# A change to a kernel

A Trainium2 kernel in raw Bass. Each change is traced through the code before it is run; then its result is given, and at the end why.

## The inputs

The reference program's inputs, by name, type and shape:

~~~text
x: float32 [4, 1024, 256]
ctx_1024: float32 [4, 77, 256]
L0_xattn_Wq: float32 [256, 1024]
L0_xattn_bq: float32 [1024]
L0_xattn_Wk: float32 [256, 1024]
L0_xattn_bk: float32 [1024]
L0_xattn_Wv: float32 [256, 1024]
L0_xattn_bv: float32 [1024]
L0_xattn_Wo: float32 [1024, 256]
L0_xattn_bo: float32 [256]
L0_xattn_gamma: float32 [256]
L0_xattn_beta: float32 [256]
L0_ffn_Wg: float32 [256, 32]
L0_ffn_W1: float32 [32, 256, 128]
L0_ffn_W2: float32 [32, 128, 256]
L0_ffn_W3: float32 [32, 256, 128]
L0_ffn_Ws1: float32 [256, 256]
L0_ffn_Ws2: float32 [256, 256]
L0_ffn_Ws3: float32 [256, 256]
~~~

## The kernel

This version passes the check below. Parts that the changes do not touch are left out, as marked.

~~~python
from contextlib import ExitStack
import concourse.bass as bass
from concourse import mybir
F32 = mybir.dt.float32
BF16 = mybir.dt.bfloat16
U8 = mybir.dt.uint8
I32 = mybir.dt.int32
U32 = mybir.dt.uint32
ALU = mybir.AluOpType
ACT = mybir.ActivationFunctionType
AX = mybir.AxisListType.X
P = 128
# ... lines 13 to 16 left out
def attention_moe_kernel(nc, x, ctx, Wq, bq, Wk, bk, Wv, bv, Wo, bo, gamma, beta,
                         Wg, W1, W2, W3, Ws1, Ws2, Ws3, out):
    B, S, D = x.shape
    SK = ctx.shape[1]
    HD = Wq.shape[1]
    DH = 64
    NH = HD // DH
    E, _, H = W1.shape
    HS = Ws1.shape[1]
    TOPK = 4
    EPS_LN, EPS_ATT = 1e-5, 1e-3
    T = B * S
    KC = D // P
# ... lines 30 to 36 left out
    TG = 4
    GT = TG * P
    NT = T // P
    NG = NT // TG
    CAP = 4 * T * TOPK // E
    REG = CAP + P
# ... lines 43 to 47 left out
    BLOCKS = -(-((T * TOPK + E * (P - 1)) // P) // NX) * NX
# ... lines 49 to 51 left out
    PACK = 4
# ... lines 53 to 57 left out
    MID = NG // 2
    RING = 4
    assert BLOCKS % PE_TURN == 0 and PE_TURN % NX == 0 and BLOCKS % ACT_TURN == 0 and LAG <= PACK and E <= 256
    assert YPAIRS == NT * GT and NG == 2 * B and KC == 2 and HS == 2 * P and H == P and SB == 3 and BLOCKS <= 2 * P and TG * D == E * E and P % E == 0 and E & (E - 1) == 0
# ... lines 62 to 64 left out
    xn2T_d = nc.dram_tensor("xn2T_d", [NG, P, KC * GT], F32, kind="Internal").ap()
    x2_d = nc.dram_tensor("x2_d", [T, D], F32, kind="Internal").ap()
    y_d = nc.dram_tensor("y_d", [YROWS, D], F32, kind="Internal").ap()
    with ExitStack() as stack:
        def sb(name, shape, dt=F32, scope=stack):
            return scope.enter_context(nc.sbuf_tensor(name, shape, dt))
        def sem(name):
            return stack.enter_context(nc.semaphore(name))
        big = sb("big", [P, E * EW])
        ew = big[:, :].rearrange("p (e n) -> p e n", e=E)
        a_at = EARLY * EW
        AVO = KC * HK + CK * D
        avo = big[:, a_at:a_at + B * AVO].rearrange("p (b n) -> p b n", b=B)
        A = avo[:, :, 0:KC * HK].rearrange("p b (k n) -> p k b n", k=KC)
        VO = avo[:, :, KC * HK:AVO].rearrange("p b (c n) -> p b c n", c=CK)
        MIDDLE = (a_at + (B - 1) * AVO) // EW
        wq_sb = big[:, 0:KC * HD].rearrange("p (k n) -> p k n", k=KC)
        xs = big[:, KC * HD:KC * HD + TG * D].rearrange("p (t d) -> p t d", t=TG)
        assert KC * HD + TG * D <= a_at and a_at + B * AVO <= E * EW
        ident = sb("ident", [P, P])
        before = sb("before", [P, P], BF16)
        onesb = sb("onesb", [P, P], BF16)
        iota_e = sb("iota_e", [P, E])
        region = sb("region", [P, E])
        region0 = sb("region0", [P, E])
        trash_p = sb("trash_p", [P, 1])
        block_i = sb("block_i", [P, 2])
        block_m = sb("block_m", [P, 2], I32)
        block_e = sb("block_e", [P, 2], I32)
        ln1 = sb("ln1", [P, NT, 2])
        ln1g = sb("ln1g", [P, 2, TG, 2])
        wg = sb("wg", [P, KC, E])
        ws13 = sb("ws13", [P, KC, 2 * HS])
        ws2 = sb("ws2", [P, KC, D])
        gamma_b = sb("gamma_b", [P, D])
        beta_b = sb("beta_b", [P, D])
        zero = sb("zero", [P, D])
        filler = sb("filler", [P, ROW])
# ... lines 103 to 108 stand in the diff
        wk_sb = sb("wk_sb", [P, KC, HD], scope=p0)
        wv_sb = sb("wv_sb", [P, KC, HD], scope=p0)
        wo_sb = sb("wo_sb", [P, HP, D], scope=p0)
        NB = 3 * HP + KC
        bias_rows = sb("bias_rows", [NB, P], scope=p0)
        biasT = sb("biasT", [P, NB], scope=p0)
        bo_h = sb("bo_h", [P, KC], scope=p0)
        bq_d = sb("bq_d", [P, HP], scope=p0)
        wq_sum = sb("wq_sum", [P, HP], scope=p0)
        wq_shift = sb("wq_shift", [P, HP], scope=p0)
        wqT = sb("wqT", [P, HP, D], scope=p0)
        kT = sb("kT", [P, HP, BK], scope=p0)
        vT = sb("vT", [P, HP, BK], scope=p0)
        voT = sb("voT", [P, B, HKP], scope=p0)
        st1 = sb("st1", [P, NT, 6], scope=p0)
        mv1 = sb("mv1", [P, NT, 2], scope=p0)
        nw1 = sb("nw1", [P, 4, NT], scope=p0)
        p0.close()
        xin = sb("xin", [P, TG, D])
# ... lines 128 to 134 stand in the diff
        count = sb("count", [P, E])
        fill_at = sb("fill_at", [P, E], I32)
        nblk_i = sb("nblk_i", [P, 2, E], I32)
        nblk = sb("nblk", [P, E])
        upto = sb("upto", [P, E, E])
        blocks_upto = sb("blocks_upto", [P, E])
        past = sb("past", [P, 2, E])
        pastn = sb("pastn", [P, 2, E])
        tabw = sb("tabw", [P, 8, 2])
        tabf = sb("tabf", [P, 2, 3])
        tab = sb("tab", [3, BLOCKS], I32)
        tabp = sb("tabp", [3, (PACK + BLOCKS) // PACK], I32)
        p1 = ExitStack()
        xnT = sb("xnT", [P, 2, KC, P], scope=p1)
        nmax = sb("nmax", [P, 2, NH], scope=p1)
        ssum = sb("ssum", [P, 2, NH], scope=p1)
        sinv = sb("sinv", [P, 2, NH], scope=p1)
        res = sb("res", [P, TG, D], scope=p1)
        scaled = sb("scaled", [P, TG, D], scope=p1)
        xres = sb("xres", [P, 2, TG, D], scope=p1)
        x2 = sb("x2", [P, 2, TG, D], scope=p1)
        rows = sb("rows", [P, 2, TG, ROW], scope=p1)
        xn2T = sb("xn2T", [P, KC, GT], scope=p1)
        st2 = sb("st2", [P, TG, 6], scope=p1)
        mv2 = sb("mv2", [P, TG, 2], scope=p1)
        nw2 = sb("nw2", [P, 4, TG], scope=p1)
        st3 = sb("st3", [P, TG, 6], scope=p1)
        mv3 = sb("mv3", [P, TG, 2], scope=p1)
        nw3 = sb("nw3", [P, 4, TG], scope=p1)
        nmr3 = sb("nmr3", [P, TG], scope=p1)
        logits = sb("logits", [P, TG, E], scope=p1)
        lmax = sb("lmax", [P, TG], scope=p1)
        lsum = sb("lsum", [P, TG], scope=p1)
        linv = sb("linv", [P, TG], scope=p1)
        lexp = sb("lexp", [P, TG, E], scope=p1)
        prob = sb("prob", [P, TG, E], scope=p1)
        top = sb("top", [P, TG, 8], scope=p1)
        topi = sb("topi", [P, TG, 8], U32, scope=p1)
        topf = sb("topf", [P, TG, TOPK], scope=p1)
        onehot = sb("onehot", [P, TG, TOPK, E], scope=p1)
        mask = sb("mask", [P, TG, E], BF16, scope=p1)
        gsum = sb("gsum", [P, E], scope=p1)
        pos = sb("pos", [P, TG, E], scope=p1)
        valid = sb("valid", [P, TG, E], scope=p1)
        base_e = sb("base_e", [P, TG, E], scope=p1)
        slot_e = sb("slot_e", [P, TG, E], scope=p1)
        pairs_e = sb("pairs_e", [P, TG, TOPK, E], scope=p1)
        picked = sb("picked", [P, TG, TOPK, E], scope=p1)
        slotf = sb("slotf", [P, TG, TOPK], scope=p1)
        slot = sb("slot", [P, 2, TG, TOPK], U32, scope=p1)
        nupto = scaled[:, :, :].rearrange("p t d -> p (t d)").rearrange("p (e f) -> p e f", e=E)
        p1.close()
        xblk = sb("xblk", [P, NX, ROW])
        xbT = sb("xbT", [P, 2, KC, P])
        eg = sb("eg", [P, 2, H])
        eh = sb("eh", [P, NH4, H])
        ehT = sb("ehT", [P, 2, P])
        eo = sm[:, :, :].rearrange("p i n -> p (i n)")[:, 0:NX * D].rearrange("p (q d) -> p q d", q=NX)
        yrow = sb("yrow", [P, NX], U32)
        base = sb("base", [P, NT, D])
        final_at = RING * TOPK * TG * D
        gate_at = final_at + RING * TG * D
        assert gate_at + 2 * KC * GT <= E * EW
        ysum = big[:, 0:final_at].rearrange("p (i k t d) -> p i k t d", i=RING, k=TOPK, t=TG)
# ... lines 199 to 204 stand in the diff
        def bank(i, n=1):
            return psum[:, i * BANK:(i + n) * BANK]
        scores_ps, pt_ps, o_ps, m_ps = bank(0, 3), bank(3, 3), bank(6), bank(7)
        def head_scores(h0, h1):
            at = h0 // HB * BANK + h0 % HB * SK
            return scores_ps[:, at:at + (h1 - h0) * SK]
        s = {n: sem(n) for n in """consts_raw consts upto_raw upto_ready
            ld_ctx ld_bias ld_wq ld_wk ld_wv ld_wo ld_bc ld_small ld_xs weights ld_base zeroed filled dummy_filled
            p0_psum p0_act p0_dve bo_h_ready bq_ready voT_padded wq_shift_ready wq_shifted
            ln1_stats ln1_aggr ln1_step ln1_ready ln1g_ready pad_ready
            xn_ready xt_psum xnT_sbuf scores_psum nmax_ready exped inverted probs_ready
            pt_psum pT_sbuf out_psum res_ready res_stats mv2_ready scaled_ready ln2_step xb_ready x2_ready
            x2_stats mv3_ready ln3_step nmr3_ready rows_ready xn2T_psum xn2T_sbuf xn2T_stored
            logits_psum logits_sbuf lmax_ready lshifted lexped lsum_ready linv_ready prob_ready top_ready topi_ready
            topf_ready onehot_ready mask_ready gsum_ready earlier_ready prefix_psum pos_sbuf valid_ready base_ready
            slot_e_ready picked_ready slotf_ready slot_ready pairs_e_ready rows_of_y_ready pair_ready weights_ready
            count_psum tab_step fill_ready tab_psum tab_ready
            s_psum s_silu s_gated z_psum z_added
            xbT_psum xbT_sbuf eh_psum eg_ready eh_ready ehT_psum ehT_sbuf yrow_ready eo_psum eo_ready
            ysum_step""".split()}
        ld_xin = [sem(f"ld_xin{t}") for t in range(TG)]
        ld_xres = [sem(f"ld_xres{p}") for p in range(2)]
        lists_ready = [sem(f"lists_ready{p}") for p in range(2)]
        x2_stored = [sem(f"x2_stored{p}") for p in range(2)]
        ld_xg = [sem(f"ld_xg{p}") for p in range(2)]
        ld_x = [sem(f"ld_xblk{i}") for i in range(NX)]
        scattered = [sem(f"scattered{i}") for i in range(NX)]
        ld_x2g = [sem(f"ld_x2g{p}") for p in range(2)]
        base_stored = [sem(f"base_stored{p}") for p in range(2)]
        ld_xg_end = sem("ld_xg_end")
        ld_y = [sem(f"ld_y{p}") for p in range(RING)]
        stored = [sem(f"stored{p}") for p in range(RING)]
        def wait(eng, name, n):
            if not isinstance(n, int) or n > 0:
                eng.wait_ge(s[name] if isinstance(name, str) else name, n)
# ... lines 240 to 251 left out
        def live(j, p):
            return not isinstance(j, int) or 0 <= 2 * j + p < NG
# ... lines 254 to 259 left out
        def phase1(eng, step):
            for g in range(2):
                for t in range(TG):
                    step(0, g, t)
            with eng.Fori(1, NG // 2) as j:
                for p in range(2):
                    for t in range(TG):
                        step(j, p, t)
        def drain(step, first, last):
            for n in range(first, last + 1):
                step(NG // 2, n // TG, n % TG)
# ... lines 271 to 282 left out
        def packed_table(eng, name, row, n):
            words = 1 + n // PACK
            regs = [eng.alloc_register(f"{name}{k}") for k in range(words)]
            def load_turn(i):
                used = words if not isinstance(i, int) or i < BLOCKS // n else 1
                eng.reg_load(regs[:used], tabp[row:row + 1, bass.ds(i * (n // PACK), used)])
# ... lines 289 to 322 left out
        def phase1_over(eng):
            for p in range(2):
                eng.wait_ge(lists_ready[p], 16 * TG * TOPK * NG // 2)
                eng.wait_ge(x2_stored[p], 16 * NG // 2)
            eng.wait_ge(s["xn2T_stored"], 16 * NG)
            eng.wait_ge(s["weights_ready"], NG)
            eng.wait_ge(s["xnT_sbuf"], NT + 1)
        block = stack.enter_context(nc.Block())
        @block.sync
        def _(sp):
# ... lines 333 to 342 left out
            for g in range(NG):
                if g:
                    sp.wait_ge(s["ln1_stats"], g * TG)
                sp.dma_start(xs, xt[g * GT:(g + 1) * GT, :].rearrange("(t p) d -> p t d", p=P)
# ... lines 347 to 352 left out
            def load_x(j, p, t):
                sp.dma_start(xin[:, t, :], xt[bass.ds(wrap(num(j, p, t), NT) * P, P), :]).then_inc(ld_xin[t], 16)
# ... lines 355 to 366 left out
            sp.wait_ge(s["consts"], 1)
            sp.dma_start(lists[DUMMY:DUMMY + P, :], dummy_rows[:, :]).then_inc(s["dummy_filled"], 16)
            phase0_over(sp)
            def step(j, p, t):
                jn, pn = ago(j, p, -1)
                if live(j, p):
                    wait(sp, "xn_ready", num(j, p, t) + 1)
                    load_x(jn, pn, t)
                if live(j, p):
                    sp.dma_start(y_d[bass.ds(num(j, p, t) * GT, GT), :].rearrange("(p r) d -> p r d", p=P),
                                 zero[:, :].unsqueeze(1).to_broadcast([P, TG, D])).then_inc(s["zeroed"], 16)
                if t == 2 and live(j, p):
                    wait(sp, "x2_ready", num(*ago(j, p, 1)) * TG)
                    sp.dma_start(xres[:, p, :, :], xt[bass.ds(num(j, p) * GT, GT), :]
                                 .rearrange("(t p) d -> p t d", p=P)).then_inc(ld_xres[p], 16)
                if t == 3 and live(*ago(j, p, 1)):
                    jh, ph = ago(j, p, 1)
                    wait(sp, "x2_ready", (num(jh, ph) + 1) * TG)
                    sp.dma_start(x2_d[bass.ds(num(jh, ph) * GT, GT), :].rearrange("(t p) d -> p t d", p=P),
                                 x2[:, ph, :, :]).then_inc(x2_stored[ph], 16)
                if t == 1 and live(*ago(j, p, 2)):
                    jh, ph = ago(j, p, 2)
                    wait(sp, "xn2T_sbuf", (num(jh, ph) + 1) * 2)
                    sp.dma_start(xn2T_d[bass.ds(num(jh, ph), 1), :, :].rearrange("o p n -> (o p) n"),
                                 xn2T[:, :, :].rearrange("p k n -> p (k n)")).then_inc(s["xn2T_stored"], 16)
            for p in range(2):
                for t in range(TG):
                    step(0, p, t)
            with sp.Fori(1, NG // 2 - 1) as j:
                for p in range(2):
                    for t in range(TG):
# ... lines 398 to 419 stand in the diff
            for t in range(TG):
                sp.wait_ge(ld_xin[t], 16 * (NG + 1))
# ... lines 422 to 438 stand in the diff
                sp.reg_load(fill_from, fill_at[0:1, e:e + E // 4])
# ... lines 440 to 448 stand in the diff
            first_row = [sp.alloc_register(f"first_row{q}") for q in range(NX)]
            def load_turn(i):
                sp.reg_load(first_row, tab[0:1, bass.ds(i * NX, NX)])
                for q in range(NX):
                    at = sp.snap(first_row[q], min_val=0, max_val=DUMMY)
                    wait(sp, "eo_ready", (i - 1) * NX + (q + 1))
# ... lines 455 to 461 stand in the diff
                sp.wait_ge(base_stored[p], 16 * MID // 2)
            for g in range(MID, NG):
                sp.dma_start(xg_end[g - MID], xn2T_d[g:g + 1, :, :].rearrange("o p (k n) -> (o p) k n", k=KC)
                             ).then_inc(ld_xg_end, 16)
            with sp.Fori(1, NG + 1) as i:
                load_turn(i)
                sp.dma_start(base[:, bass.ds((i - 1) * TG, TG), :], x2_d[bass.ds((i - 1) * GT, GT), :]
                             .rearrange("(t p) d -> p t d", p=P)).then_inc(s["ld_base"], 16)
            with sp.Fori(NG + 1, TURNS) as i:
                load_turn(i)
            sp.wait_ge(s["eo_psum"], BLOCKS)
            for q in range(NX):
                sp.wait_ge(scattered[q], 16 * TURNS)
            def load_y(g):
                wait(sp, "ysum_step", (g - RING + 1) * TOPK)
                for k in range(TOPK):
                    sp.dma_start(ysum[:, g % RING, k, :, :], y_d[g * GT + k * T:(g + 1) * GT + k * T, :]
                                 .rearrange("(t p) d -> p t d", p=P)).then_inc(ld_y[g % RING], 16)
            def store_final(g):
                wait(sp, "ysum_step", (g + 1) * TOPK)
                sp.dma_start(ot[g * GT:(g + 1) * GT, :].rearrange("(t p) d -> p t d", p=P), final[:, g % RING, :, :]
                             ).then_inc(stored[g % RING], 16)
            for g in range(RING):
                load_y(g)
            for g in range(NG):
                if g + RING < NG:
                    load_y(g + RING)
                store_final(g)
            for p in range(RING):
                sp.wait_ge(stored[p], 16 * NG // RING)
        @block.gpsimd
        def _(pool):
            kw = dict(allow_small_or_imprecise_dtypes=True)
            raw = [pool.memset(ident[:, :], 0.0),
                   pool.memset(before[:, :], 1.0),
                   pool.memset(onesb[:, :], 1.0),
                   pool.memset(filler[:, :], 0.0),
                   pool.memset(before_sum[:, :, :], 0.0),
                   pool.iota(iota_e[:, :], [[1, E]], base=0, channel_multiplier=0, **kw),
                   pool.iota(region[:, :], [[REG, E]], base=-TRASH, channel_multiplier=-1, **kw),
                   pool.iota(region0[:, :], [[REG, E]], base=0, channel_multiplier=0, **kw),
                   pool.iota(trash_p[:, :], [[0, 1]], base=TRASH, channel_multiplier=1, **kw),
                   pool.iota(block_m[:, :], [[P, 2]], base=0, channel_multiplier=1),
                   pool.iota(block_i[:, :], [[P, 2]], base=0, channel_multiplier=1, **kw),
                   pool.iota(pair[:, :, :], [[P, TG], [T, TOPK]], base=0, channel_multiplier=1, **kw),
# ... lines 507 to 510 left out
            for rows_sb, at in ((filler, YPAIRS), (dummy_rows, YPAIRS + E * P)):
                pool.iota(rows_sb[:, Y_AT:W_AT], [[P, E]], base=at, channel_multiplier=1, **kw).then_inc(s["consts_raw"], 1)
            pool.affine_select(out=ident[:, :], in_=ident[:, :], compare_op=ALU.not_equal, fill=1.0, base=0,
                               pattern=[[-1, P]], channel_multiplier=1).then_inc(s["consts_raw"], 1)
            pool.affine_select(out=before[:, :], in_=before[:, :], compare_op=ALU.is_gt, fill=0.0, base=0,
# ... lines 516 to 521 left out
            pool.affine_select(out=upto[:, :, :], in_=upto[:, :, :], compare_op=ALU.is_ge, fill=0.0, base=0,
# ... lines 523 to 525 left out
            def step(j, p, t):
# ... lines 527 to 531 left out
                if t == 0 and live(*ago(j, p, 1)):
                    jh, ph = ago(j, p, 1)
                    wait(pool, ld_xres[ph], (jh + 1) * 16)
                    pool.tensor_tensor(xres[:, ph, :, :], xres[:, ph, :, :],
                                       beta_b[:, :].unsqueeze(1).to_broadcast([P, TG, D]), ALU.add
# ... lines 537 to 549 left out
            phase1(pool, step)
            drain(step, 0, 2 * TG - 1)
            pool.wait_ge(s["zeroed"], 16 * NT)
# ... lines 553 to 564 left out
        def p0_copy(eng, dst, src, bias=None):
# ... lines 566 to 571 left out
            return nc.vector.tensor_scalar(dst, src, bias, None, ALU.add)
# ... lines 573 to 598 left out
        def _(act):
# ... lines 600 to 606 left out
            def norm_x(j, p, t):
                wait(act, "ln1g_ready", num(j, p) + 1)
                wait(act, "res_ready", num(j, p, t) + (1 - TG))
                wait(act, ld_xin[t], (num(j, p) + 1) * 16)
                nc.scalar.activation(xn[:, t, :], xin[:, t, :], ACT.Identity, scale=ln1g[:, p, t, 0:1],
# ... lines 612 to 617 left out
            def move_xn2T(jh, ph, half):
                g = num(jh, ph)
                wait(act, "xn2T_stored", g * 16)
                wait(act, "xn2T_psum", g * 2 + (half + 1))
                nc.scalar.activation(xn2T[:, :, half * 2 * P:(half + 1) * 2 * P],
                                     m_ps.rearrange("p (k n) -> p k n", k=KC), ACT.Copy).then_inc(s["xn2T_sbuf"], 1)
# ... lines 624 to 628 left out
            def step(j, p, t):
                jh, ph = ago(j, p, 1)
                j2, p2 = ago(j, p, 2)
                if t == 1 and live(j2, p2):
                    wait(act, "slot_e_ready", num(j2, p2))
                    wait(act, "prefix_psum", num(j2, p2) + 1)
                    nc.scalar.activation(pos[:, :, :].rearrange("p t e -> p (t e)"), m_ps[:, 0:TG * E], ACT.Copy
                                         ).then_inc(s["pos_sbuf"], 1)
# ... lines 637 to 669 left out
                if t == 3 and live(jh, ph):
                    wait(act, "lshifted", num(jh, ph))
                    wait(act, "logits_psum", num(jh, ph) + 1)
                    nc.scalar.activation(logits[:, :, :].rearrange("p t e -> p (t e)"), m_ps[:, 0:TG * E], ACT.Copy
# ... lines 674 to 681 left out
            phase1(act, step)
            drain(step, 0, 1)
            def shared_silu(g, c):
                wait(act, "s_gated", (g - 1) * 2 + (c + 1))
                wait(act, "s_psum", g * 2 + (c + 1))
                nc.scalar.activation((sg if g < MID else sg_end)[:, c, :], bank(c), ACT.Silu).then_inc(s["s_silu"], 1)
            act.wait_ge(s["pt_psum"], NT * 3)
            shared_silu(0, 0)
            shared_silu(0, 1)
            drain(step, 2, TG)
            shared_silu(1, 0)
            drain(step, TG + 1, 2 * TG - 1)
            shared_silu(1, 1)
            for g in range(2, MID):
# ... lines 696 to 712 left out
            for g in range(MID, NG):
                for c in range(KC):
                    shared_silu(g, c)
        def rsqrt(dve, name, base, var, eps, w):
            def after(i):
                dve.wait_ge(s[name], base + i)
            nc.vector.tensor_scalar(w[:, 0, :], var, eps, None, ALU.add).then_inc(s[name], 1)
# ... lines 720 to 723 left out
            nc.vector.tensor_scalar(w[:, 2, :].bitcast(I32), w[:, 1, :].bitcast(I32), -1.0, float(RSQRT_SEED),
                                    ALU.mult, ALU.add).then_inc(s[name], 1)
            for k in range(NEWTON):
# ... lines 727 to 732 left out
                nc.vector.scalar_tensor_tensor(w[:, 2, :], w[:, 1, :], 1.5, w[:, 2, :], ALU.add, ALU.mult
                                               ).then_inc(s[name], 1)
        @block.vector
        def _(dve):
# ... lines 737 to 743 left out
            def shift_wq():
                dve.wait_ge(s["p0_act"], moved_by["act"].index(("wq", HP - 1)) + 1)
                dve.wait_ge(s["bq_ready"], 1)
                nc.vector.scalar_tensor_tensor(wq_shift[:, :], wq_sum[:, :], -1.0 / D, bq_d[:, :], ALU.mult, ALU.add
                                               ).then_inc(s["wq_shift_ready"], 1)
                dve.wait_ge(s["wq_shift_ready"], 1)
                for j in range(HP):
                    nc.vector.tensor_scalar(wqT[:, j, :], wqT[:, j, :], wq_shift[:, j:j + 1], None, ALU.add
# ... lines 752 to 754 left out
            for q in products:
# ... lines 756 to 772 left out
                if q == norm_at:
                    dve.wait_ge(s["ln1_aggr"], NT)
# ... lines 775 to 781 left out
                    nc.vector.tensor_scalar(ln1[:, :, 1], nw1[:, 3, :], 1.0, None, ALU.add).then_inc(s["ln1_ready"], 1)
            def group_ln1(j, p):
                wait(dve, "xn_ready", (num(j, p) - 1) * TG)
                nc.vector.tensor_scalar(ln1g[:, p, :, :], ln1[:, bass.ds(wrap(num(j, p), NG) * TG, TG), :], 1.0, None, ALU.mult
# ... lines 786 to 805 left out
            def third_norm(jh, ph):
# ... lines 807 to 809 left out
                for t in range(TG):
                    wait(dve, "scaled_ready", g * TG + (t + 1))
                    wait(dve, x2_stored[ph], jh * 16)
                    wait(dve, "rows_ready", (g - 1) * TG)
                    nc.vector.scalar_tensor_tensor(x2[:, ph, t, :], scaled[:, t, :], nw2[:, 2, t:t + 1],
                                                   xres[:, ph, t, :], ALU.mult, ALU.add).then_inc(s["x2_ready"], 1)
# ... lines 816 to 836 left out
            def choose(jh, ph):
                g = num(jh, ph)
                wait(dve, "lexped", g + 1)
                nc.vector.tensor_reduce(lsum[:, :], lexp[:, :, :], AX, ALU.add).then_inc(s["lsum_ready"], 1)
# ... lines 841 to 859 left out
                with nc.allow_low_precision(reason="sums of at most one 1"):
                    nc.vector.tensor_reduce(mask[:, :, :], onehot[:, :, :, :].rearrange("p t k e -> p t e k"), AX,
                                            ALU.add).then_inc(s["mask_ready"], 1)
                wait(dve, "mask_ready", g + 1)
                nc.vector.tensor_reduce(gsum[:, :], mask[:, :, :].rearrange("p t e -> p e t"), AX, ALU.add
# ... lines 865 to 872 left out
                nc.vector.tensor_tensor(before_sum[:, 1 - ph, :], before_sum[:, ph, :], gsum[:, :], ALU.add
                                        ).then_inc(s["earlier_ready"], 1)
                wait(dve, "pairs_e_ready", g + 1)
                nc.vector.tensor_scalar(pair[:, :, :], pair[:, :, :], float(GT), None, ALU.add).then_inc(s["pair_ready"], 1)
                wait(dve, lists_ready[ph], jh * (16 * TG * TOPK))
                with nc.allow_low_precision(reason="whole numbers, sums of one of them and zeros"):
                    nc.vector.tensor_reduce(rows[:, ph, :, Y_AT:W_AT],
                                            pairs_e[:, :, :, :].rearrange("p t k e -> p t e k"), AX, ALU.add
# ... lines 881 to 883 left out
            def place(jh, ph):
                g = num(jh, ph)
                wait(dve, "pos_sbuf", g + 1)
                nc.vector.tensor_scalar(valid[:, :, :], pos[:, :, :], float(CAP), None, ALU.is_lt
                                        ).then_inc(s["valid_ready"], 1)
                nc.vector.tensor_tensor(base_e[:, :, :], pos[:, :, :],
                                        region[:, :].unsqueeze(1).to_broadcast([P, TG, E]), ALU.add
# ... lines 891 to 899 left out
                nc.vector.tensor_reduce(slotf[:, :, :], picked[:, :, :, :], AX, ALU.add).then_inc(s["slotf_ready"], 1)
                wait(dve, "slotf_ready", g + 1)
                nc.vector.tensor_scalar(slot[:, ph, :, :], slotf[:, :, :], trash_p[:, 0:1], None, ALU.add
                                        ).then_inc(s["slot_ready"], 1)
            def step(j, p, t):
# ... lines 905 to 916 left out
                        nc.vector.tensor_reduce(mx.rearrange("p (b h) -> p b h", b=2) if i == 0 else mx, sc, AX, ALU.max,
                                                negate=True).then_inc(s["nmax_ready"], 1)
                if t == 1 and live(*ago(j, p, -1)) and live(j, p):
                    group_ln1(*ago(j, p, -1))
                if t == 0 and live(*ago(j, p, 2)):
                    choose(*ago(j, p, 2))
                if t == 1 and live(*ago(j, p, 2)):
                    place(*ago(j, p, 2))
                if t == 2 and live(*ago(j, p, 1)):
                    third_norm(*ago(j, p, 1))
                jm, pm, tm = tile_ago(j, p, t, 2)
                if live(jm, pm):
                    m = num(jm, pm, tm)
                    wait(dve, "scaled_ready", m + 1 - TG)
                    wait(dve, "out_psum", m + 1)
                    nc.vector.tensor_tensor(res[:, tm, :], o_ps[:, 0:D], xn[:, tm, :], ALU.add
                                            ).then_inc(s["res_ready"], 1)
                    wait(dve, "res_ready", m + 1)
                    nc.vector.bn_stats(st2[:, tm, :], res[:, tm, :]).then_inc(s["res_stats"], 1)
                if t == 1 and live(*ago(j, p, 1)):
                    second_norm(*ago(j, p, 1))
                if live(j, p):
                    wait(dve, "probs_ready", n - 1)
                    wait(dve, "exped", (n + 1) * SB)
                    nc.vector.reciprocal(sinv[:, t % 2, :], ssum[:, t % 2, :]).then_inc(s["inverted"], 1)
            phase1(dve, step)
            drain(step, 0, 2)
            def shared_gate(g, c):
                wait(dve, "z_psum", g * 2)
                wait(dve, "s_silu", g * 2 + (c + 1))
                sg_in, sh_out = (sg, sh) if g < MID else (sg_end, sh_end)
# ... lines 948 to 975 stand in the diff
            tab_op(nc.vector.tensor_copy(nblk[:, :], nblk_i[:, 1, :]))
            dve.wait_ge(s["upto_ready"], 1)
            tab_op(nc.vector.tensor_tensor(nupto[:, :, :], upto[:, :, :],
                                           nblk[:, :].unsqueeze(1).to_broadcast([P, E, E]), ALU.mult))
            tab_op(nc.vector.tensor_reduce(blocks_upto[:, :], nupto[:, :, :], AX, ALU.add))
            tab_op(nc.vector.tensor_tensor(past[:, :, :], blocks_upto[:, :].unsqueeze(1).to_broadcast([P, 2, E]),
                                           block_i[:, :].unsqueeze(2).to_broadcast([P, 2, E]), ALU.is_le))
            tab_op(nc.vector.tensor_tensor(pastn[:, :, :], past[:, :, :],
                                           nblk[:, :].unsqueeze(1).to_broadcast([P, 2, E]), ALU.mult))
            expert, first, at, row, row1, past_end, turn_e, turned = (tabw[:, i, :] for i in range(8))
            tab_op(nc.vector.tensor_reduce(expert, past[:, :, :], AX, ALU.add))
            tab_op(nc.vector.tensor_reduce(first, pastn[:, :, :], AX, ALU.add))
            tab_op(nc.vector.tensor_tensor(at, block_i[:, :], first, ALU.subtract))
            tab_op(nc.vector.tensor_scalar(row, expert, float(REG), None, ALU.mult))
            tab_op(nc.vector.scalar_tensor_tensor(row1, at, float(P), row, ALU.mult, ALU.add))
            tab_op(nc.vector.tensor_scalar(tabf[:, :, 0], row1, float(DUMMY), None, ALU.min))
            tab_op(nc.vector.tensor_scalar(tabf[:, :, 1], expert, float(E - 1), None, ALU.min))
            tab_op(nc.vector.tensor_scalar(past_end, expert, float(E), None, ALU.is_ge))
            tab_op(nc.vector.tensor_scalar(block_e[:, :], block_m[:, :], E - 1, None, ALU.bitwise_and))
            tab_op(nc.vector.tensor_copy(turn_e, block_e[:, :]))
            tab_op(nc.vector.tensor_tensor(turned, past_end, turn_e, ALU.mult))
            tab_op(nc.vector.tensor_tensor(tabf[:, :, 2], tabf[:, :, 1], turned, ALU.subtract))
            shared_gate(1, 1)
            add_shared(1)
            shared_gate(2, 0)
            shared_gate(2, 1)
            dve.wait_ge(s["tab_psum"], 1)
            nc.vector.tensor_copy(tab[:, :], o_ps[0:3, 0:BLOCKS]).then_inc(s["tab_ready"], 1)
            nc.vector.tensor_copy(tabp[:, :].bitcast(U8)[:, PACK:PACK + BLOCKS], o_ps[0:3, 0:BLOCKS]
                                  ).then_inc(s["tab_ready"], 1)
            add_shared(2)
            shared_gate(3, 0)
            shared_gate(3, 1)
            add_shared(3)
# ... lines 1010 to 1025 left out
            def sum_group(g):
# ... lines 1027 to 1029 left out
                for k in range(TOPK):
# ... lines 1031 to 1035 left out
                    so_far = ysum[:, p, k - 1, :, :] if k else base[:, g * TG:(g + 1) * TG, :]
                    nc.vector.tensor_tensor(out_sb.rearrange(flat), ysum[:, p, k, :, :].rearrange(flat),
                                            so_far.rearrange(flat), ALU.add).then_inc(s["ysum_step"], 1)
            dve.wait_ge(s["ld_base"], 16 * NG)
            for g in range(MID, NG):
                shared_gate(g, 0)
                shared_gate(g, 1)
                sum_group(g - MID)
                add_shared(g)
            for g in range(MID, NG):
                if g == MID:
                    dve.wait_ge(s["z_added"], 2 * NG)
                sum_group(g)
        @block.tensor
        def _(pe):
            mm = nc.tensor.matmul
# ... lines 1052 to 1054 left out
            def product(q):
# ... lines 1056 to 1069 left out
                if kind in "kv":
# ... lines 1071 to 1073 left out
                    for k in range(KC):
                        last = mm(ps[:, 0:BK], w_sb[:, k, q[1] * P:(q[1] + 1) * P], ctxT[:, k, :], start=k == 0,
                                  stop=k == KC - 1)
                    return last
                if kind == "a":
                    _, d, h = q
                    half = slice(h % 2 * DH, (h % 2 + 1) * DH)
                    pe.wait_ge(s["wq_shifted"], h // 2 + 1)
                    p0_moved(pe, ("k", h // 2))
                    return mm(ps[:, 0:BK], wqT[half, h // 2, d * P:(d + 1) * P], kT[half, h // 2, :], start=True,
                              stop=True)
                if kind == "vo":
                    _, d, h = q
                    half = slice(h % 2 * DH, (h % 2 + 1) * DH)
                    pe.wait_ge(s["ld_wo"], 16)
                    p0_moved(pe, ("v", h // 2))
                    return mm(ps[:, 0:BK], wo_sb[half, h // 2, d * P:(d + 1) * P], vT[half, h // 2, :], start=True,
# ... lines 1091 to 1105 left out
            def transpose_x(j, p, t):
                wait(pe, "xn_ready", num(j, p, t) + 1)
                for k in range(KC):
                    last = transpose(pt_ps[:, HKP + k * P:HKP + (k + 1) * P], xn[:, t, k * P:(k + 1) * P])
# ... lines 1110 to 1113 left out
            def step(j, p, t):
                n = num(j, p, t)
                b = batch(j, p)
                if live(j, p):
                    wait(pe, "xnT_sbuf", n + 1)
                    for c in range(SB):
# ... lines 1120 to 1122 left out
                        for k in range(KC):
                            last = mm(head_scores(h0, h1), xnT[:, t % 2, k, :], A[:, k, bass.ds(b, 1), cols],
# ... lines 1125 to 1128 left out
                def transpose_rows(jr, pr, half):
                    for tt in range(2):
                        for k in range(KC):
                            last = transpose(m_ps[:, (k * 2 + tt) * P:(k * 2 + tt + 1) * P],
                                             rows[:, pr, half * 2 + tt, k * P:(k + 1) * P])
                    last.then_inc(s["xn2T_psum"], 1)
                if t == 1 and live(j2, p2):
# ... lines 1136 to 1138 left out
                    for tt in range(TG):
                        counts = m_ps[:, tt * E:(tt + 1) * E]
                        mm(counts, before[:, :], mask[:, tt, :], start=True, stop=False)
                        for earlier in range(tt):
                            mm(counts, onesb[:, :], mask[:, earlier, :], start=False, stop=False)
                        last = mm(counts, onesb[:, :], before_sum[:, p2, :], start=False, stop=True)
                    last.then_inc(s["prefix_psum"], 1)
                if t == 3 and live(jh, ph):
                    wait(pe, "pos_sbuf", num(jh, ph))
# ... lines 1148 to 1154 left out
                jo, po, to = tile_ago(j, p, t, 2)
                if live(jo, po):
                    m = num(jo, po, to)
                    wait(pe, "res_ready", m)
                    for c in range(CK):
                        if c % 4 == 0:
                            wait(pe, "pT_sbuf", m * 3 + (c // 4 + 1))
                        last = mm(o_ps[:, 0:D], pT[:, to % 2, c, :], VO[:, bass.ds(batch(jo, po), 1), c, :],
                                  start=c == 0, stop=c == CK - 1)
                    last.then_inc(s["out_psum"], 1)
                if t == 3 and live(jh, ph):
                    wait(pe, "xn2T_sbuf", num(jh, ph) * 2 + 1)
                    wait(pe, "rows_ready", num(jh, ph) * TG + 4)
                    transpose_rows(jh, ph, 1)
                if live(jm, pm):
                    m = num(jm, pm, tm)
                    wait(pe, "pT_sbuf", m * 3)
                    wait(pe, "xnT_sbuf", min(m + 3, NT + 1) if isinstance(m, int) else m + 3)
                    wait(pe, "probs_ready", m + 1)
                    for c in range(CK):
                        last = transpose(pt_ps[:, c * P:(c + 1) * P], sm[:, tm % 2, c * P:(c + 1) * P])
                        if c % 4 == 3 or c == CK - 1:
                            last.then_inc(s["pt_psum"], 1)
                if t == 3 and live(jh, ph):
                    wait(pe, "xn2T_sbuf", num(jh, ph) * 2 + 2)
                    for tt in range(TG):
                        for k in range(KC):
                            last = mm(m_ps[:, tt * E:(tt + 1) * E], xn2T[:, k, tt * P:(tt + 1) * P], wg[:, k, :],
                                      start=k == 0, stop=k == KC - 1)
                    last.then_inc(s["logits_psum"], 1)
            phase1(pe, step)
            drain(step, 0, 1)
            pe.wait_ge(s["exped"], NT * SB)
            pe.wait_ge(s["pT_sbuf"], NT * 3)
            pe.wait_ge(s["xnT_sbuf"], NT + 1)
            def s_up(g, c):
                if g < MID:
                    wait(pe, ld_xg[g % 2], g // 2 * 16 + 16)
# ... lines 1193 to 1199 stand in the diff
                                  start=k == 0, stop=k == KC - 1)
                last.then_inc(s["s_psum"], 1)
            def s_down(g):
                wait(pe, "s_gated", g * 2 + 2)
                hT = sh if g < MID else sh_end
                for t in range(TG):
                    if t % 2 == 0:
                        wait(pe, "z_added", (g - 1) * 2 + (t // 2 + 1))
                    for c in range(KC):
                        last = mm(bank(4 + t // 2)[:, t % 2 * D:(t % 2 + 1) * D], hT[:, c, t * P:(t + 1) * P],
                                  ws2[:, c, :], start=c == 0, stop=c == KC - 1)
                    if t % 2:
                        last.then_inc(s["z_psum"], 1)
            s_up(0, 0)
            s_up(0, 1)
            drain(step, 2, TG - 1)
            s_up(1, 0)
# ... lines 1217 to 1229 stand in the diff
                last = transpose(o_ps[0:3, n * P:n * P + size], tabf[0:size, n, :])
            last.then_inc(s["tab_psum"], 1)
            s_up(3, 0)
            s_down(2)
            s_up(3, 1)
            s_down(3)
            pe.wait_ge(s["weights"], 16 * (2 * KC + 1) * (TG + 2))
            pe.wait_ge(s["tab_ready"], 2)
            pe.wait_ge(s["z_added"], 2 * MID)
            def block_T(b, q, _):
                x = q % NX
                wait(pe, "xbT_sbuf", b - 1)
                wait(pe, ld_x[x], (b - x) * (16 // NX) + 16)
                for k in range(KC):
                    last = transpose(bank(q % 2)[:, k * P:(k + 1) * P], xblk[:, x, k * P:(k + 1) * P])
                last.then_inc(s["xbT_psum"], 1)
            def block_up(b, q, e):
                wait(pe, "eh_ready", b - 1)
                wait(pe, "xbT_sbuf", b + 1)
                for k in range(KC):
                    last = mm(bank(2 + q % 2)[:, 0:2 * H], xbT[:, q % 2, k, :],
                              ew[:, bass.ds(e, 1), k * 2 * H:(k + 1) * 2 * H], start=k == 0, stop=k == KC - 1)
                last.then_inc(s["eh_psum"], 1)
            def block_hT(b, q, _):
                wait(pe, "ehT_sbuf", b - 1)
                wait(pe, "eh_ready", b + 1)
                transpose(bank(4 + q % 2)[:, 0:P], eh[:, q % NH4, :]).then_inc(s["ehT_psum"], 1)
            def block_down(b, q, e):
                wait(pe, "eo_ready", b - 1)
                wait(pe, "ehT_sbuf", b + 1)
                mm(bank(6 + q % 2)[:, 0:D], ehT[:, q % 2, :], ew[:, bass.ds(e, 1), 2 * D:3 * D], start=True, stop=True
# ... lines 1261 to 1263 left out
            s_up(MID, 0)
            s_up(MID, 1)
            for g in range(MID, NG):
                if g + 1 < NG:
                    s_up(g + 1, 0)
                s_down(g)
                if g + 1 < NG:
# ... lines 1271 to 1290 left out
~~~

## The check

Each version is built for the chip and then run in the instruction-level simulator with its race detector on. The run must end, and the outputs must be finite and agree with the reference within bounds. A version can fail by a data race, a semaphore race, a deadlock, NaN or inf, wrong values, a read of memory that it has not written, or a refusal by the build. The simulator fills memory that was never written with NaN and refuses most reads of bytes that still belong to an earlier tile.

## Change 1, to the kernel above

~~~diff
--- before.py
+++ after.py
@@ -103,6 +103,7 @@
         dummy_rows = sb("dummy_rows", [P, ROW])
         pair = sb("pair", [P, TG, TOPK])
         before_sum = sb("before_sum", [P, 2, E], BF16)
+        early = sb("early", [P, 3, TG, D])
         p0 = ExitStack()
         ctx_sb = sb("ctx_sb", [SK, B, D], scope=p0)
         ctxT = sb("ctxT", [P, KC, BK], scope=p0)
@@ -128,7 +129,9 @@
         xn = sb("xn", [P, TG, D])
         sm = sb("sm", [P, 2, HKP])
         pT = sb("pT", [P, 2, CK, P])
-        x2g = (xin[:, :, :], xn[:, :, :])
+        as_k = "p t d -> p (t d)"
+        xg_mid = [early[:, i, :, :].rearrange(as_k).rearrange("p (k n) -> p k n", k=KC) for i in range(2)]
+        x2g = (xin[:, :, :], xn[:, :, :], early[:, 2, :, :], early[:, 0, :, :])
         xg = pT[:, :, 0:KC * TG, :].rearrange("p i (k c) n -> p i k (c n)", k=KC)
         sg = sm[:, 0, 0:KC * GT].rearrange("p (k n) -> p k n", k=KC)
         sh = sm[:, 1, 0:KC * GT].rearrange("p (k n) -> p k n", k=KC)
@@ -199,6 +202,8 @@
         final = big[:, final_at:gate_at].rearrange("p (i t d) -> p i t d", i=RING, t=TG)
         sg_end = big[:, gate_at:gate_at + KC * GT].rearrange("p (k n) -> p k n", k=KC)
         sh_end = big[:, gate_at + KC * GT:gate_at + 2 * KC * GT].rearrange("p (k n) -> p k n", k=KC)
+        xg_mid += [xg[:, 0, :, :], xg[:, 1, :, :]]
+        assert MID == len(x2g) == len(xg_mid)
         xg_end = [xg[:, 0, :, :], xg[:, 1, :, :]] + [x[:, :, :].rearrange("p t d -> p (t d)").rearrange("p (k n) -> p k n", k=KC)
                                                      for x in (xin, xn)]
         psum = stack.enter_context(nc.psum_tensor("psum", [P, 8 * BANK], F32))
@@ -398,22 +403,26 @@
                         step(j, p, t)
             for t in range(TG):
                 step(NG // 2 - 1, 0, t)
+            def load_xg(g):
+                sp.dma_start(xg_mid[g], xn2T_d[g:g + 1, :, :].rearrange("o p (k n) -> (o p) k n", k=KC)
+                             ).then_inc(ld_xg[g % 2], 16)
+            def load_x2g(g):
+                sp.dma_start(x2g[g], x2_d[g * GT:(g + 1) * GT, :].rearrange("(t p) d -> p t d", p=P)
+                             ).then_inc(ld_x2g[g % 2], 16)
+            sp.wait_ge(s["xn2T_stored"], 16 * MID)
+            for p in range(2):
+                sp.wait_ge(x2_stored[p], 16 * MID // 2)
+            load_xg(0)
+            load_xg(1)
+            load_x2g(2)
             sp.wait_ge(s["scores_psum"], (NT - 2 * TG) * SB)
             sp.wait_ge(s["out_psum"], NT - 2 * TG)
             for t in range(TG):
                 load_experts(EARLY + (MIDDLE - EARLY) * t // TG, EARLY + (MIDDLE - EARLY) * (t + 1) // TG, "weights")
                 step(NG // 2 - 1, 1, t)
-            def load_xg(g):
-                wait(sp, "s_psum", (g - 1) * 2)
-                sp.dma_start(xg[:, g % 2, :, :], xn2T_d[g:g + 1, :, :].rearrange("o p (k n) -> (o p) k n", k=KC)
-                             ).then_inc(ld_xg[g % 2], 16)
-            def load_x2g(g):
-                wait(sp, base_stored[g % 2], g // 2 * 16)
-                sp.dma_start(x2g[g % 2], x2_d[g * GT:(g + 1) * GT, :].rearrange("(t p) d -> p t d", p=P)
-                             ).then_inc(ld_x2g[g % 2], 16)
             def store_base(g):
                 wait(sp, "z_added", (g + 1) * 2)
-                sp.dma_start(x2_d[g * GT:(g + 1) * GT, :].rearrange("(t p) d -> p t d", p=P), x2g[g % 2]
+                sp.dma_start(x2_d[g * GT:(g + 1) * GT, :].rearrange("(t p) d -> p t d", p=P), x2g[g]
                              ).then_inc(base_stored[g % 2], 16)
             drain(step, 0, 1)
             sp.wait_ge(s["out_psum"], NT)
@@ -422,17 +431,17 @@
             sp.wait_ge(s["xn_ready"], NT + 2)
             sp.wait_ge(s["xt_psum"], NT + 1)
             sp.wait_ge(s["res_ready"], NT)
-            for p in range(2):
-                sp.wait_ge(x2_stored[p], 16 * (NG // 2 - p))
-            sp.wait_ge(s["xn2T_stored"], 16 * (NG - 1))
+            for g in range(2, MID):
+                sp.wait_ge(ld_xg[g % 2], 16)
+                load_xg(g)
             for g in range(2):
-                load_xg(g)
                 load_x2g(g)
             sp.wait_ge(s["scores_psum"], NT * SB)
             load_experts(MIDDLE, E, "weights")
+            sp.wait_ge(s["s_psum"], 2)
+            sp.wait_ge(ld_x2g[1], 16)
+            load_x2g(3)
             drain(step, 2, 2 * TG - 1)
-            load_xg(2)
-            load_xg(3)
             sp.wait_ge(s["fill_ready"], 1)
             fill_from = [sp.alloc_register(f"fill{k}") for k in range(E // 4)]
             for e in range(0, E, E // 4):
@@ -440,9 +449,6 @@
                 for r in fill_from:
                     at = sp.snap(r, min_val=0, max_val=DUMMY - P)
                     sp.dma_start(lists[bass.ds(at, P), :], filler[:, :]).then_inc(s["filled"], 16)
-            for g in range(2):
-                store_base(g)
-                load_x2g(g + 2)
             sp.wait_ge(s["filled"], 16 * E)
             sp.wait_ge(s["dummy_filled"], 16)
             sp.wait_ge(s["tab_ready"], 1)
@@ -455,7 +461,7 @@
                     sp.dma_start(xblk[:, q, :], lists[bass.ds(at, P), :]).then_inc(ld_x[q], 16)
             phase1_over(sp)
             load_turn(0)
-            for g in range(2, MID):
+            for g in range(MID):
                 store_base(g)
             sp.wait_ge(s["s_psum"], 2 * MID)
             for p in range(2):
@@ -948,28 +954,28 @@
                 nc.vector.tensor_tensor(sh_out[:, c, :], sg_in[:, c, :], bank(2 + c), ALU.mult).then_inc(s["s_gated"], 1)
             def add_shared(g):
                 if g < MID:
-                    wait(dve, ld_x2g[g % 2], g // 2 * 16 + 16)
+                    wait(dve, ld_x2g[g % 2], 32 if g != 1 else 16)
                 for half in range(2):
                     wait(dve, "z_psum", g * 2 + (half + 1))
-                    to = x2g[g % 2][:, 2 * half:2 * half + 2, :] if g < MID else base[:, g * TG + 2 * half:g * TG + 2 * half + 2, :]
+                    to = x2g[g][:, 2 * half:2 * half + 2, :] if g < MID else base[:, g * TG + 2 * half:g * TG + 2 * half + 2, :]
                     to = to.rearrange("p t d -> p (t d)")
                     nc.vector.tensor_tensor(to, to, bank(4 + half), ALU.add).then_inc(s["z_added"], 1)
             dve.wait_ge(s["pt_psum"], NT * 3)
             shared_gate(0, 0)
             shared_gate(0, 1)
             drain(step, 3, TG)
-            shared_gate(1, 0)
-            add_shared(0)
-            drain(step, TG + 1, 2 * TG - 1)
             tab_ops = [0]
             def tab_op(ins):
                 ins.then_inc(s["tab_step"], 1)
                 tab_ops[0] += 1
                 dve.wait_ge(s["tab_step"], tab_ops[0])
-            tab_op(nc.vector.memset(tabp[:, :], 0))
             dve.wait_ge(s["count_psum"], 1)
-            tab_op(nc.vector.tensor_scalar(count[:, :], m_ps[:, 0:E], float(CAP), None, ALU.min))
+            tab_op(nc.vector.tensor_scalar(count[:, :], o_ps[:, 0:E], float(CAP), None, ALU.min))
             nc.vector.tensor_tensor(fill_at[:, :], count[:, :], region0[:, :], ALU.add).then_inc(s["fill_ready"], 1)
+            drain(step, TG + 1, 2 * TG - 1)
+            shared_gate(1, 0)
+            add_shared(0)
+            tab_op(nc.vector.memset(tab[:, :], 0))
             tab_op(nc.vector.tensor_scalar(nblk_i[:, 0, :], count[:, :], float(P - 1), None, ALU.add))
             tab_op(nc.vector.tensor_scalar(nblk_i[:, 1, :], nblk_i[:, 0, :], P.bit_length() - 1, None,
                                            ALU.logical_shift_right))
@@ -1193,7 +1199,7 @@
                 else:
                     wait(pe, ld_xg_end, 16 * (NG - MID))
                 wait(pe, "s_gated", (g - 1) * 2 + (c + 1))
-                xT = xg[:, g % 2, :, :] if g < MID else xg_end[g - MID]
+                xT = xg_mid[g] if g < MID else xg_end[g - MID]
                 for n in range(2):
                     for k in range(KC):
                         last = mm(bank(2 * n + c), ws13[:, k, n * HS + c * P:n * HS + (c + 1) * P], xT[:, k, :],
@@ -1217,13 +1223,13 @@
             s_down(0)
             drain(step, TG, 2 * TG - 1)
             pe.wait_ge(s["earlier_ready"], NG)
-            pe.wait_ge(s["pos_sbuf"], NG)
-            mm(m_ps[:, 0:E], onesb[:, :], before_sum[:, NG % 2, :], start=True, stop=True).then_inc(s["count_psum"], 1)
+            pe.wait_ge(s["res_ready"], NT)
+            mm(o_ps[:, 0:E], onesb[:, :], before_sum[:, NG % 2, :], start=True, stop=True
+               ).then_inc(s["count_psum"], 1)
             s_up(1, 1)
             s_up(2, 0)
             s_down(1)
             s_up(2, 1)
-            pe.wait_ge(s["res_ready"], NT)
             pe.wait_ge(s["tab_step"], TAB_OPS)
             for n in range(2):
                 size = min(P, BLOCKS - n * P)
~~~

### Trace

1. The diff, hunk by hunk.
 - Hunk 1 adds `early`, [P, 3, TG, D] F32, persistent.
 - Hunk 2 makes `x2g` four buffers: xin, xn, early 2, early 0. It starts `xg_mid` with early 0 and early 1.
 - Hunk 3 appends the two `xg` halves (in pT) to `xg_mid`.
 - Hunk 4 moves the `xn2T_d` and `x2_d` loads for groups 0, 1 and 2 ahead on SP. It drops the `s_psum` and `base_stored` waits inside the loaders.
 - Hunk 5 replaces the late `x2_stored` and `xn2T_stored` waits by `ld_xg` waits, and loads xg 2, xg 3, x2g 0, 1 and 3.
 - Hunks 6 and 7 move `store_base(0..1)` behind `load_turn(0)`.
 - Hunk 8 (DVE) changes the `ld_x2g` thresholds, takes the count from `o_ps`, computes `fill_at` earlier, and turns `memset(tabp[:, :], 0)` into `memset(tab[:, :], 0)`.
 - Hunk 9 (PE) reads `xg_mid[g]`.
 - Hunk 10 puts the count matmul in `o_ps` behind `res_ready` NT.

2. Sizes. `assert MID == len(x2g) == len(xg_mid)` gives MID = 4, so NG = 8, B = 4, NT = 32, T = 4096. KC = 2 gives D = 256, and TG * D = E * E gives E = 32. `early` is 3*4*256*4 = 12288 bytes per partition. `big` alone is about 96 KiB with EW = 3*D, as the `ew` slices suggest. HKP, ROW and NX stand in omitted lines, so the total cannot be formed. It stays a risk, not a finding.

3. Are the early loads ordered after their stores? SP first waits `xn2T_stored` at 64. By then, after step(3,0,3), it has issued the stores of groups 0 to 4. Could increments of group 4 help meet 64? `move_xn2T` for group 4 waits `xn2T_stored` at g*16 = 64, and SP issues that store only after `xn2T_sbuf` reaches 10. Group 4's increments therefore follow the full 64.
 For `x2_stored[1]` at 32, groups 1, 3 and 5 have been issued. `third_norm` of group 5 waits `x2_stored[ph]` at jh*16 = 32 before it writes x2, and SP's store waits `x2_ready` 24. For `x2_stored[0]`, group 4 also has jh = 2 and waits 32. The waits have one meaning each.

4. `ld_xg`: loads 0 and 1 go to early 0 and early 1. Could load 2 count towards the PE's wait of 16 for group 0? `sp.wait_ge(ld_xg[g % 2], 16)` stands before `load_xg(g)` for g = 2 and 3, so no. Groups 2 and 3 need 32. The destination pT is free by `out_psum` NT, waited just above.

5. `ld_x2g`: parity 0 carries loads 2 and 0, possibly both in flight. The DVE waits 32 for g = 0 and g = 2, which needs both complete. Parity 1: group 1 waits 16, and load 3 is issued only after `sp.wait_ge(ld_x2g[1], 16)`. Group 3 waits 32. Load 3 overwrites early 0 after `s_psum` reaches 2, that is after `s_up(0,0)` and `s_up(0,1)` have read it. Closed.

6. Buffers xin and xn: x2g 0 and 1 still follow the waits on ld_xin, xn_ready, xt_psum and res_ready. Their later reuse as `xg_end` follows `base_stored[p]` at 16*MID//2 = 32, which means all four base stores. The `x2_d` rows that a store rewrites were read by the matching load, which the DVE waited for before `z_added`. Closed.

7. Does SP block anything in the new order? `s_psum` ≥ 2 needs only `s_up(0, *)`, which the PE runs before its drain(2..) and whose data SP has already loaded. The PE's `s_down(0)` needs `s_gated` 2, which the DVE gives before drain(3, TG). `earlier_ready` 8 comes from `choose` at drain index TG, before the DVE's wait on `count_psum`. The PE's drain up to index 7 needs DVE results from no later than index TG, and ACT's `shared_silu(1, 0)` needs `s_psum` 3 and `s_gated` 1. The DVE then runs drain(TG+1..) and `shared_gate(1, 0)`. Moving `store_base` later delays only base_stored, whose sole remaining waiter is SP itself. No cycle shows in the printed lines.

8. The count in `o_ps`. The last `res` add reads that bank at drain index 1, and `res_ready` NT orders the matmul after it. Banks 0 to 5 serve s_up and s_down, so bank 6 is not theirs. The table transposes write `o_ps[0:3, ...]` only after `tab_step` TAB_OPS, and the count read is one of those ops. `start=True` opens a fresh group, which by the Trainium skill's PSUM page overwrites. Removing the `pos_sbuf` wait is safe because `m_ps` is no longer written here. `fill_at` needs only count and region0. TAB_OPS still balances: one memset out, one in.

9. The memset. Which bytes does each table need?
 - `tab` is [3, BLOCKS], and `nc.vector.tensor_copy(tab[:, :], o_ps[0:3, 0:BLOCKS])` writes all of it. Clearing it beforehand does nothing useful.
 - `tabp` is [3, (PACK + BLOCKS) // PACK] words, and its only other printed writer is `tabp[:, :].bitcast(U8)[:, PACK:PACK + BLOCKS]`. With PACK = 4 that covers bytes 4 to 3+BLOCKS. Bytes 0 to 3 of each row, word 0, are left out.
 Before the change, `memset(tabp[:, :], 0)` wrote word 0.

10. Is word 0 read? `packed_table` loads `tabp[row:row + 1, bass.ds(i * (n // PACK), used)]`. At turn i = 0 the start is word 0 and `used` is `1 + n // PACK`, so word 0 is the first word loaded. At i = 1 the start is n // PACK, inside the written part, and the last turn's single word is also written. Only the first turn meets the gap, and it always does.
 Could another printed line write the word? The name `tabp` appears in its allocation, the U8 copy and this load. `reg_load` is traced into the instruction stream whether or not the block's look-back byte is later used.

11. What do the bytes hold? `tabp` is allocated after `p0.close()`, so its address may fall on a phase 0 tensor, or on memory never touched. Either way word 0 has no write under this name. An old tensor's bytes are refused, and fresh memory holds the NaN fill; either way it is a read of memory that it has not written. The omitted lines decide how the look-back byte is consumed.

12. Ranking. The loads, semaphore counts and bank move close in steps 3 to 8. The certain fault is word 0 of `tabp`, read at the first turn of an engine that loads this table, on every schedule, before any final output exists. A space refusal is possible but unsupported by a full sum. Forecast: the run stops at the packed-table load, as a read of bytes never written as `tabp`.

Verdict before the run: it reads memory that it has not written, or goes out of bounds (chance of passing: 5 in 100).

### Result

The version read memory that it had not written, or went out of bounds.

~~~text
RuntimeError: Attempt to read data for sbuf tensor tabp (id: 63) accessed memory that's potentially conflicting with
  - wqT (line 70, 
~~~

## Trying a fix

Steps 9 to 11 found this fault. The message names `tabp` (id: 63) and, before it is cut, `wqT`: the unwritten word 0 still belongs to that phase 0 tensor. The repair must clear `tabp` before its byte copy; the misdirected memset is the place.

~~~diff
--- before.py
+++ after.py
@@ -976,5 +976,5 @@
             shared_gate(1, 0)
             add_shared(0)
-            tab_op(nc.vector.memset(tab[:, :], 0))
+            tab_op(nc.vector.memset(tabp[:, :], 0))
             tab_op(nc.vector.tensor_scalar(nblk_i[:, 0, :], count[:, :], float(P - 1), None, ALU.add))
             tab_op(nc.vector.tensor_scalar(nblk_i[:, 1, :], nblk_i[:, 0, :], P.bit_length() - 1, None,
~~~

The memset again writes every word of `tabp`, word 0 included. Its `tab_op` wait puts it before the U8 copy, and `tab_ready` 2 still follows both. `tab` is written whole by its own copy, and the number of counted table operations stays the same. No space is added. The remaining risk is a fault in the moved loads or bases that the stop hid, though the printed orders close, so a pass is likely. Chance of passing: 90 in 100.

The patched version passed the check.

The run passed, which confirms that the retargeted memset removes the refused read; the patched version was not run on a chip. The patch cures the fault, since it writes word 0 before the load. It gives up only the clearing of `tab`, which the later full copy made needless, and keeps the rest of the change. The moved loads, the bases and the count in `o_ps` passed together; no run tested any of those hunks alone.

## Why change 1 failed

A buffer that shares space with an earlier tensor owns only the bytes written under its own name, and most reads of any other byte are refused. That rule comes from the simulator's ownership check. Before the change, `memset(tabp[:, :], 0)` protected the load: it wrote whole rows, ahead of the offset U8 copy on the same engine, and `tab_op` waited for it.

On a chip the load would return leftover `wqT` bits in word 0. Whether any byte of that word is then used as an expert index lies in omitted lines, so harm there is unclear; not run.

The trace in hindsight. The forecast was right, and steps 9 and 10 decided it. Step 11 left open whether the address falls "on a phase 0 tensor, or on memory never touched"; the message settles it as `wqT`. The space doubt of steps 2 and 12 is settled too, since the patched version keeps `early` and passed. Step 2 rested on a guess at `EW`, step 7 partly on unprinted steps. Step 11 leaves the use of the look-back byte to omitted lines, and the result does not show it.

To carry over. When a change retargets or drops a clearing write, list the byte ranges of the old buffer that its remaining writes cover before each load and compare them with what that load reads, above all where a table is written at an offset such as `PACK`.
